# A change to a kernel

A Trainium2 kernel in raw Bass. Each change is traced through the code before it is run; then its result is given, and at the end why.

## The inputs

From the reference program:

~~~python
kernel_name = 'mk_cond_resid_d4_seqx_r8_958dd9'
~~~

The reference program's inputs, by name, type and shape:

~~~text
x: float32 [128, 32, 256]
itok_B_1_198: int32 [128]
itok_Bx257_0_4111: int32 [128, 257]
itok_B_37_3939: int32 [128]
itok_B_0_6: int32 [128]
itok_B_0_7: int32 [128]
fside_8xS_0: float32 [8, 32]
L0_cond_weights: float32 [200, 32, 32]
L1_cond_Wq: float32 [256, 256]
L1_cond_Wk: float32 [128, 256]
L1_cond_Wv: float32 [128, 256]
L1_cond_Wo: float32 [256, 256]
L1_cond_q_norm_scale: float32 [32]
L1_cond_k_norm_scale: float32 [32]
L1_cond_k_blocks: float32 [4112, 4, 16, 32]
L1_cond_v_blocks: float32 [4112, 4, 16, 32]
L2_cond_W: float32 [256, 256]
L2_cond_A: float32 [8, 16, 256]
L2_cond_Bm: float32 [8, 256, 16]
L2_cond_scalings: float32 [8]
L3_cond_weights: float32 [8, 32, 32]
~~~

## The kernel

This version passes the check below. Parts that the changes do not touch are left out, as marked.

~~~python
import numpy as np
import concourse.bass as bass
from concourse import mybir
from contextlib import ExitStack
F32 = mybir.dt.float32
I32 = mybir.dt.int32
ALU = mybir.AluOpType
ACT = mybir.ActivationFunctionType
AX = mybir.AxisListType
P = 128
B, T, D = 128, 32, 256
ROWS = B * T
BPT = P // T
TILES = ROWS // P
G, GSZ, HD = 4, 2, 32
# ... lines 16 to 18 left out
BLK = 16
# ... lines 20 to 22 left out
SCALE = 256.0 ** -0.5
EPS = 1e-6
THETA = 10000.0
ROW_G = BLK * HD
ROW_B = G * ROW_G
WS = 3
NW = B * WS
RS = 11
RSP = 12
KEYS = RS * BLK
KC = KEYS // 2
PH = 4
PB = B // PH
PROWS = PB * T
UROWS = PROWS // 2
OFFS = WINDOW + BLK - 2
# ... lines 39 to 56 left out
def build(nc, a):
    ctx = ExitStack()
    with ctx:
        def sb(name, shape, dt=F32):
            return ctx.enter_context(nc.sbuf_tensor(name, shape, dt))
        def sem(name):
            return ctx.enter_context(nc.semaphore(name))
        def dram(name, shape, dt=F32):
            return nc.dram_tensor(name, shape, dt, kind="Internal").ap()
# ... lines 66 to 69 left out
        v_by_block = a["L1_cond_v_blocks"].rearrange("n g o d -> n (g o d)")
        w0_by_b = dram("w0_by_b", [B, T * T])
        w3_by_b = dram("w3_by_b", [B, T * T])
        b3_by_b = dram("b3_by_b", [B, T])
        writer_keys = dram("writer_keys", [NW])
# ... lines 75 to 81 stand in the diff
        k_slots = dram("k_slots", [2, B * RSP], I32)
        v_slots = dram("v_slots", [2, B * G * RSP], I32)
        ident = sb("ident", [P, P])
        wqkv = sb("wqkv", [P, 2, 512])
        woT = sb("woT", [P, GSZ, D])
# ... lines 87 to 93 stand in the diff
        b3_all = sb("b3_all", [P, TILES])
        tables = sb("tables", [P, 2, TILES, HD])
        q_area = sb("q_area", [P, 2048])
        q_tables = q_area[:, :].rearrange("p (a i d) -> p a i d", a=2, i=TILES)
        k_perm = [[t.rearrange("p a b -> p (a b)").rearrange("p (o e) -> p o e", o=BLK // 2) for t in two]
                  for two in ((tables[:, 0], tables[:, 1]), (spare[:, :].rearrange("p (a b) -> p a b", a=2), wqkv[:, :, 0:512]))]
        gain = sb("gain", [P, 2, HD])
        mask_wide = sb("mask_wide", [P, KEYS + OFFS])
        mask_at = sb("mask_at", [1, B], I32)
        eps_t = sb("eps_t", [P, 1])
        slot_idx = sb("slot_idx", [P, PH, 2 * 3 + 2 * RSP], I32)
        slot_now = sb("slot_now", [P, 2 * 3 + 2 * RSP], I32)
        kv_col = sb("kv_col", [P, 8], I32)
        cols = sb("cols", [P, 16])
# ... lines 108 to 110 left out
        arena = sb("arena", [P, 25600])
# ... lines 112 to 114 left out
        back_kv = arena[:, 12288:24576].rearrange("p (j o n e) -> p j n o e", j=WS, o=BLK, n=2)
# ... lines 116 to 119 left out
        kT = arena[:, 11776:17408].rearrange("p (b k) -> p b k", b=PB)
# ... lines 121 to 162 left out
        table_i = sb("table_i", [P, NBLK], I32)
        kv_bc_i = sb("kv_bc_i", [P, 2, B], I32)
        r_int = sb("r_int", [P, 2 * RSP + 2 * G * RSP], I32)
        n_idx_bc = sb("n_idx_bc", [P, B], I32)
        def cut(at, n):
            return ring[:, at:at + n]
        PAIR = 2 * P
        PAIRS = TILES // 2
# ... lines 171 to 178 stand in the diff
        sq = [cut(2560 + 512 * s, 512) for s in range(2)]
# ... lines 180 to 186 stand in the diff
        since_w = cut(7776, 2 * B)
        angle = cut(2560, 512).rearrange("p (i f) -> p i f", i=TILES)
        turn_a = cut(3072, 512).rearrange("p (i f) -> p i f", i=TILES)
        turn_b = cut(3584, 512).rearrange("p (i f) -> p i f", i=TILES)
        turn_c = cut(4096, 512).rearrange("p (i f) -> p i f", i=TILES)
        pos_f = cut(2080, 32)
        inv_f = cut(2112, 16)
        gathered = [cut(0, 1024), cut(6656, 1024)]
        gathered_b = cut(5632, 32)
        PR = 4
        shifted = [cut(352 * s, 352).rearrange("p (j k) -> p j k", j=2) for s in range(3)]
        probs = [cut(1056 + 352 * s, 352).rearrange("p (j k) -> p j k", j=2) for s in range(PR)]
        normed = [cut(2464 + 352 * s, 352).rearrange("p (j k) -> p j k", j=2) for s in range(PR)]
        pT = [cut(3872 + 512 * s, 512) for s in range(2)]
        masks = [cut(4896 + KEYS * s, KEYS) for s in range(8)]
        x3 = [cut(6304 + 256 * s, 256) for s in range(2)]
        o_t = [cut(6816 + 256 * s, 256) for s in range(2)]
# ... lines 204 to 210 stand in the diff
        names = """weights_in qkv_in const_in table_in kv_in idx_in w0_gath w3_gath w0_eye w3_eye w0_out w3_out w0_in w3_in b3_in
# ... lines 212 to 223 stand in the diff
        def rounds(do, last):
            for r in range(last):
                do(r, r % 4, lambda lo, hi=99: lo <= r < hi)
        def phases(eng, do):
            do(0, False, True)
# ... lines 229 to 240 left out
        for oc in range(2):
            for h in range(GSZ):
                wtr.append((wo_p[:, oc, h, :],
                            woT[:, h, oc * P:oc * P + P], False))
            for c in range(2):
                wtr.append((w_n[:, oc, c * P:c * P + P], wT[:, c, oc * P:oc * P + P], False))
            wtr.append((a_n[:, oc * P:oc * P + P], aT[:, oc, :], False))
            wtr.append((bm_n[:, oc].rearrange("p n r -> p (n r)"), bT[:, oc * P:oc * P + P], False))
# ... lines 249 to 255 stand in the diff
            for dst, src in ((table_i[:, :], a["itok_Bx257_0_4111"]),
                             (kv_col[:, 0:1], a["itok_B_37_3939"].rearrange("(b o) -> b o", o=1))):
                sp.dma_start(dst, src).then_inc(S["table_in"], 16)
            lens = a["itok_B_37_3939"].rearrange("(o b) -> o b", o=1)
            sp.dma_start(kv_bc_i[:, 0, :], lens.broadcast_to([P, B])).then_inc(S["kv_in"], 16)
            for dst, src in ((wq_n, a["L1_cond_Wq"].rearrange("(c p) d -> p c d", p=P)),
                             (wk_n, a["L1_cond_Wk"]), (wv_n, a["L1_cond_Wv"])):
                sp.dma_start(dst, src).then_inc(S["qkv_in"], 16)
            sp.wait_ge(S["dve_tab"], 1)
            sp.dma_start(writer_keys.rearrange("(j b) -> b j", j=WS), wkey, allow_slow_non_contiguous=True).then_inc(S["keys_out"], 16)
            sp.wait_ge(S["keys_out"], 16)
            sp.dma_start(wkey_bc, writer_keys.rearrange("(o w) -> o w", o=1).broadcast_to([P, NW])).then_inc(S["keys_back"], 16)
            def a1(r, s4, on):
                if on(0, PAIRS):
                    if on(4):
                        sp.wait_ge(S["l0_done"], r - 3)
                    sp.dma_start(xt[s4], x_rows[PAIR * r:PAIR * r + PAIR, :].rearrange("(i p) d -> p i d", p=P)
                                 ).then_inc(S[f"xt_in{s4}"], 16)
                if on(3, PAIRS + 3):
                    here = r - 3
                    sp.wait_ge(S["x1_ready"], r - 2)
                    sp.dma_start(x1_T.rearrange("c p r -> p c r")[:, :, PAIR * here:PAIR * here + PAIR], x1t[here % 2]
                                 ).then_inc(S[f"x1_out{here % 2}"], 16)
                if r == 2:
                    for dst, src in ((wo_n, a["L1_cond_Wo"].rearrange("(c p) d -> p c d", p=P)),
# ... lines 281 to 284 left out
                        sp.dma_start(dst, src).then_inc(S["weights_in"], 16)
            rounds(a1, PAIRS + 3)
            for s in range(2):
                sp.wait_ge(S[f"x1_out{s}"], 16 * (PAIRS // 2))
            def a2(r, s4, on):
                if on(0, PAIRS):
                    if on(4):
                        sp.wait_ge(S["q_done"], r - 3)
                    elif on(2):
                        sp.wait_ge(S["kv_done"], PAIRS)
                    sp.dma_start(x1q[s4], x1_T.rearrange("c p r -> p c r")[:, :, PAIR * r:PAIR * r + PAIR]
                                 ).then_inc(S[f"x1_in{s4}"], 16)
                if r == 3:
                    sp.wait_ge(S["w3_out"], 32)
                    sp.dma_start(b3_all[:, :], b3_by_b.rearrange("(i j) d -> (j d) i", j=BPT), allow_slow_non_contiguous=True).then_inc(S["b3_in"], 16)
# ... lines 300 to 307 stand in the diff
            def load_w3(ph):
                for j in range(BPT):
                    sp.dma_start(w3_bd[T * j:T * j + T, :, T * j:T * j + T],
                                 w3_by_b.rearrange("(i j) (t d) -> j t i d", j=BPT, d=T)[j][:, bass.ds(ph * 8, 8), :]
                                 ).then_inc(S["w3_in"], 16)
            def store(ph, i):
# ... lines 314 to 321 stand in the diff
                             ).then_inc(S[f"x1_unit{half}"], 16)
            def phase(ph, later, more):
                if later:
                    sp.wait_ge(S["x3_done"], 8 * ph - 4)
                load_x1(ph, 0)
                if later:
                    for i in range(4, 8):
                        store(ph - 1, i)
                    sp.wait_ge(S["x3_done"], 8 * ph)
                load_x1(ph, 1)
                if later:
                    sp.wait_ge(S["l3_done"], 8 * ph)
                else:
# ... lines 335 to 350 stand in the diff
            for i in range(4, 8):
                store(PH - 1, i)
            for s in range(2):
                sp.wait_ge(S[f"out_done{s}"], 16 * PH * 4)
        @block.gpsimd
        def _(pool):
            g = nc.gpsimd
            steps = [0]
            def link(ins):
                ins.then_inc(S["pool_step"], 1)
                steps[0] += 1
                pool.wait_ge(S["pool_step"], steps[0])
# ... lines 363 to 365 left out
            g.iota(kv_col[:, 1:2], pattern=[[0, 1]], base=0, channel_multiplier=1).then_inc(S["pool_const"], 1)
            for f in range(HD // 2):
                g.memset(inv_f[:, f:f + 1], float(INV_FREQ[f])).then_inc(S["pool_const"], 1)
            g.memset(eps_t[:, :], EPS).then_inc(S["pool_const"], 1)
# ... lines 370 to 376 left out
            link(g.affine_select(out=ident[:, :], in_=ident[:, :], compare_op=ALU.not_equal, fill=1.0, base=0,
                                 pattern=[[-1, P]], channel_multiplier=1))
# ... lines 379 to 401 left out
            def slots_out(n):
# ... lines 403 to 406 left out
            def slots_back(n):
                pool.wait_ge(S["slots_out"], 32 * n + 32)
                pool.dma_start(slot_idx[:, :, 3 * n:3 * n + 3],
                               k_slots[n].rearrange("(h p u) -> p h u", p=P, u=3)).then_inc(S["slots_back"], 16)
                pool.dma_start(slot_idx[:, :, 6 + RSP * n:6 + RSP * n + RSP],
                               v_slots[n].rearrange("(h p r) -> p h r", p=P, r=RSP)).then_inc(S["slots_back"], 16)
            NG = 3 + RS
            def gather(n, i, idx):
                done = ("orig_in", "merged_in")[n]
                if i < 3:
                    g.indirect_dma_start(k_raw[:, i].rearrange("p g o d -> p (g o d)"), None, (k_by_block, merged_k)[n],
                                         bass.IndirectOffsetOnAxis(ap=idx[:, 3 * n + i:3 * n + i + 1], axis=0),
                                         bounds_check=(CACHE, NW)[n] - 1, oob_is_err=False).then_inc(S[done], 16)
                else:
                    r = i - 3
                    c = 6 + RSP * n + r
                    g.indirect_dma_start(v_raw[:, ROW_G * r:ROW_G * (r + 1)], None, (v_by_head, merged_v_by_head)[n],
                                         bass.IndirectOffsetOnAxis(ap=idx[:, c:c + 1], axis=0),
                                         bounds_check=(CACHE, NW)[n] * G - 1, oob_is_err=False).then_inc(S[done], 16)
            slots_out(0)
            pool.wait_ge(S["weights_in"], 16 * 5)
            for oc in range(2):
                g.tensor_tensor(w_n[:, oc, oc * P:oc * P + P], w_n[:, oc, oc * P:oc * P + P], ident[:, :], op=ALU.add
                                ).then_inc(S["w_eye"], 1)
                for h in range(GSZ):
                    g.tensor_copy(wo_p[:, oc, h, :].rearrange("p (g d) -> p g d", g=G),
                                  wo_n[:, oc, :].rearrange("p (g h d) -> p g h d", g=G, h=GSZ)[:, :, h, :]).then_inc(S["w_eye"], 1)
            pool.wait_ge(S["w3_gath"], 32)
            for j in range(BPT):
                m = mask_wide[T * j:T * j + T, :]
                link(g.memset(m, 0.0))
                link(g.affine_select(out=m, in_=m, compare_op=ALU.is_ge, fill=NEG, base=OFFS,
# ... lines 439 to 445 stand in the diff
                pool.wait_ge(S["rows_ready"], r + 1)
                pool.wait_ge(S["v_copied"], r + 1)
                for i in range(2):
                    g.indirect_dma_start(block_rows, bass.IndirectOffsetOnAxis(ap=row_idx[:, 2 * r + i:2 * r + i + 1], axis=0),
# ... lines 450 to 484 stand in the diff
            def phase(ph, later, more):
                for b in range(PB + 1):
                    if b < PB:
                        if b >= 8:
                            pool.wait_ge(S["shifted_done"], 2 * (ph * PB + b - 7))
                        elif later:
                            pool.wait_ge(S["shifted_done"], 2 * (ph * PB))
                        at = pool.value_load(mask_at[0:1, bass.ds(ph * PB + b, 1)], min_val=0, max_val=OFFS)
                        g.tensor_tensor(masks[b % 8], mask_wide[:, bass.ds(at, KEYS)],
                                        cols[:, 15:16].broadcast_to([P, KEYS]), op=ALU.add).then_inc(S["mask_ready"], 1)
                    if more and b >= 1:
                        if b == 1:
                            for half in range(2):
                                pool.wait_ge(S[f"k_sorted{half}"], 3 * ph + 3)
# ... lines 499 to 508 left out
                        if b == 2 + NG:
                            pool.wait_ge(S["orig_in"], 16 * NG * (ph + 2))
# ... lines 511 to 515 left out
        def _(pe):
            mm = nc.tensor.matmul
# ... lines 518 to 525 left out
            def a1(r, s4, on):
                s = s4 % 2
                if on(0, PAIRS):
# ... lines 529 to 531 left out
                    for i in range(2):
                        for c in range(2):
                            last = mm(bank[s][:, c * PAIR + i * P:c * PAIR + i * P + P], xt[s4][:, i, c * P:c * P + P],
                                      w0_bd[r // 8][:, (2 * r + i) % 16, :], start=True, stop=True)
                    last.then_inc(S["l0_done"], 1)
                if on(1, PAIRS + 1):
# ... lines 538 to 541 left out
                    for i in range(2):
                        for c in range(2):
                            last = mm(bank[2 + (r - 1) % 4][:, i * 256:i * 256 + 256], x1t[1 - s][:, c, i * P:i * P + P],
# ... lines 545 to 548 left out
                    nc.tensor.transpose(bank[7][0:T, 0:B], row_to, ident[:, :]).then_inc(S["idx_turned"], 1)
# ... lines 550 to 560 left out
            def a2(r, s4, on):
                s = s4 % 2
                if on(0, PAIRS):
# ... lines 564 to 569 left out
                    for i in range(2):
                        for c in range(2):
                            last = mm(bank[2 + s4][:, i * 256:i * 256 + 256], x1q[s4][:, c, i * P:i * P + P],
                                      wqkv[:, c, 0:D], start=c == 0, stop=c == 1)
                    last.then_inc(S["q_done"], 1)
                if on(2, PAIRS + 2):
# ... lines 576 to 580 left out
                    for h in range(GSZ):
                        for i in range(2):
                            last = nc.tensor.transpose(bank[6 + s][:, h * PAIR + i * P:h * PAIR + i * P + P],
# ... lines 584 to 586 left out
            def finish(w, piece, first):
                unit, half, turn = w
                r0 = UROWS * half
                what, q = piece
                if what == "y":
# ... lines 592 to 596 left out
                    for h in range(GSZ):
                        last = mm(bank[5 + q][:, :], woT[:, h, q * P:q * P + P], oT_ph[:, h, r0:r0 + UROWS],
                                  start=h == 0, stop=h == GSZ - 1)
                    last.then_inc(S["y_done"], 1)
                elif what == "lo":
                    pe.wait_ge(S["y_moved"], 2 * unit + 2)
                    for c in range(2):
                        last = mm(bank[5][:, :], aT[:, c, :], xT_ph[:, c, r0:r0 + UROWS], start=c == 0, stop=c == 1)
                    last.then_inc(S["lo_done"], 1)
                elif what == "x3":
# ... lines 607 to 612 left out
                    mm(bank[6][:, 0:D], low[:, q * P:q * P + P], bT[:, :], start=False, stop=True).then_inc(S["x3_done"], 1)
                else:
                    pe.wait_ge(S["x3_moved"], 4 * unit + q + 1)
                    pe.wait_ge(S["w3_in"], 16 * BPT * turn)
                    if q or not first:
                        pe.wait_ge(S["l3_moved"], 4 * unit + q)
                    mm(bank[7][:, 0:D], w3_bd[:, 4 * half + q, :], x3[q % 2], start=True, stop=True).then_inc(S["l3_done"], 1)
            def transpose_keys(ph, u, later):
                if u == 0 and later:
                    pe.wait_ge(S["shifted_done"], 2 * (ph * PB))
                for half in range(2):
                    pe.wait_ge(S[f"k_sorted{half}"], 3 * ph + u + 1)
                for n in range(4 * u, 4 * u + 4):
                    if n >= 2:
                        pe.wait_ge(S[f"ktr_moved{n % 2}"], 6 * ph + n // 2)
                    for o in range(4):
                        last = nc.tensor.transpose(bank[n % 2][:, o * P:o * P + P], k_perm[u % 2][(n % 4) // 2][:, 4 * (n % 2) + o, :], ident[:, :])
                    last.then_inc(S["ktr_done"], 1)
            def phase(ph, later, more):
                pe.wait_ge(S["merged_in"], 16 * (3 + RS) * (ph + 1))
                for half in range(2):
                    pe.wait_ge(S[f"ktr_moved{half}"], 6 * ph + 6)
# ... lines 635 to 650 stand in the diff
                            c, d4 = n // 8, n % 8
                            if n >= 3:
                                pe.wait_ge(S[f"vtr_moved{(n - 3) % 2}"], 8 * ph + (n - 3) // 2 + 1)
                            elif later:
                                pe.wait_ge(S["pt_moved"], ph * PB)
                                pe.wait_ge(S["o_moved"], 4 * ph)
                            for d in range(4):
                                dd = 4 * d4 + d
                                last = nc.tensor.transpose(bank[2 + n % 3][0:KC, d * P:d * P + P],
                                                           v_raw[:, c * KC * HD + dd:(c + 1) * KC * HD:HD], ident[:, :])
                            last.then_inc(S["vtr_done"], 1)
                    b = step - LAG
                    if 0 <= b < PB:
                        pe.wait_ge(S["norm_done"], 2 * (ph * PB + b + 1))
                        if b >= 2:
                            pe.wait_ge(S["pt_moved"], ph * PB + b - 1)
                        elif b == 0:
                            pe.wait_ge(S["vtr_moved0"], 8 * ph + 8)
                            pe.wait_ge(S["vtr_moved1"], 8 * ph + 8)
                        for c in range(2):
                            for j in range(2):
                                last = nc.tensor.transpose(bank[2 + b % 2][0:KC, (2 * c + j) * P:(2 * c + j + 1) * P],
                                                           normed[b % PR][:, j, c * KC:c * KC + KC], ident[:, :])
                        last.then_inc(S["pt_done"], 1)
                    b = step - LAG - 1
                    if b >= 0:
                        pe.wait_ge(S["pt_moved"], ph * PB + b + 1)
                        if b % 8 == 0 and (later or b):
                            pe.wait_ge(S["o_moved"], 4 * ph + b // 8)
                        for c in range(2):
                            for g in range(G):
                                last = mm(bank[4][HD * g:HD * g + HD, (b % 8) * 64:(b % 8) * 64 + 64],
# ... lines 683 to 697 left out
        def _(dve):
            v = nc.vector
            steps = [0]
            def link(ins):
                ins.then_inc(S["dve_pre"], 1)
                steps[0] += 1
                dve.wait_ge(S["dve_pre"], steps[0])
# ... lines 705 to 766 left out
            for j in range(WS):
                link(v.tensor_scalar(same_key, wkey_bc, wblk[:, j:j + 1], None, ALU.is_equal))
                v.scalar_tensor_tensor(later_key, order_bc, own_w[:, j:j + 1], same_key, ALU.is_gt, ALU.mult
                                       ).then_inc(S["key_step"], 1)
                v.tensor_tensor_reduce(out=scrap, in0=same_key, in1=order_bc, scale=1.0, scalar=0.0, op0=ALU.mult, op1=ALU.max,
                                       accum_out=limits[:, 2, j:j + 1]).then_inc(S["key_step"], 1)
                dve.wait_ge(S["key_step"], 4 * j + 2)
                v.tensor_tensor_reduce(out=scrap[:, 0:2 * B], in0=later_key[:, 0:2 * B], in1=since_w, scale=1.0, scalar=0.0,
                                       op0=ALU.mult, op1=ALU.max, accum_out=limits[:, 0, j:j + 1]).then_inc(S["key_step"], 1)
                v.tensor_tensor_reduce(out=scrap[:, 2 * B:], in0=later_key[:, 2 * B:], in1=m_bc, scale=1.0, scalar=0.0,
                                       op0=ALU.mult, op1=ALU.max, accum_out=limits[:, 1, j:j + 1]).then_inc(S["key_step"], 1)
                dve.wait_ge(S["key_step"], 4 * j + 4)
            v.tensor_tensor(steps_j, limits[:, :, 1:3], limits[:, :, 0:2], op=ALU.subtract).then_inc(S["key_step"], 1)
# ... lines 780 to 783 left out
            link(v.scalar_tensor_tensor(at_o, past2, -float(BLK), at_o, ALU.mult, ALU.add))
            dve.wait_ge(S["key_step"], 4 * WS + 1)
            for n, t in enumerate((until, since, to_w)):
                link(v.tensor_scalar(t, past1, steps_j[:, n, 0:1], limits[:, n, 0:1], ALU.mult, ALU.add))
                link(v.scalar_tensor_tensor(t, past2, steps_j[:, n, 1:2], t, ALU.mult, ALU.add))
            link(v.tensor_tensor(until, until, at_o, op=ALU.add))
            link(v.tensor_scalar(until, until, float(BLK) - 0.5, float(BIG), ALU.is_gt, ALU.mult))
            link(v.tensor_tensor(since, since, at_o, op=ALU.is_gt))
            link(v.scalar_tensor_tensor(until, since, float(BIG), until, ALU.mult, ALU.add))
# ... lines 793 to 799 stand in the diff
                    o, m = 16 * half, 16 - 16 * half
                    for part, at in ((0, o), (1, m)):
                        link(v.tensor_tensor(out_t[:, part, :, o:o + 16], tables[:, part, :, o:o + 16], gain_b(at), op=ALU.mult))
            dve.wait_ge(S["act_pre"], 4)
            put_gain(0, q_tables)
            put_gain(1, tables)
            def match_step(n):
                link(v.scalar_tensor_tensor(scrap, wkey_bc, read_blk[:, n:n + 1], order_bc, ALU.is_equal, ALU.mult))
# ... lines 808 to 810 left out
            def scale_heads(ps, heads, rs, chain):
                v.tensor_tensor(by_head(nrm, heads), ps,
                                rs.rearrange("p (i h) -> p i h", i=2)[:, :, :, None].broadcast_to([P, 2, heads, HD]),
                                op=ALU.mult).then_inc(S[chain], 1)
            def rotate_heads(heads, table, at, chain):
                v.tensor_tensor(by_head(rot_c, heads), by_head(nrm, heads),
                                table[:, 0, at, :][:, :, None, :].broadcast_to([P, 2, heads, HD]), op=ALU.mult).then_inc(S[chain], 1)
# ... lines 818 to 822 left out
            def a1(r, s4, on):
# ... lines 824 to 828 left out
                if on(2, PAIRS + 2):
                    base = 5 * (r - 2)
# ... lines 831 to 837 left out
                        v.tensor_copy(row_idx[T * j:T * j + T, :], bank[7][0:T, j:B:BPT]).then_inc(S["idx_ready"], 1)
# ... lines 839 to 860 left out
            def a2(r, s4, on):
# ... lines 862 to 866 left out
                if on(2, PAIRS + 2):
                    base = 5 * (r - 2)
# ... lines 869 to 886 left out
            def finish(w, piece, first):
                unit, half, batch0, turn = w
                r0 = UROWS * half
                what, q = piece
                if what == "y":
                    dve.wait_ge(S[f"x1_unit{half}"], 16 * turn)
                    dve.wait_ge(S["y_done"], 2 * unit + q + 1)
                    v.tensor_tensor(xT_ph[:, q, r0:r0 + UROWS], bank[5 + q][:, :], xT_ph[:, q, r0:r0 + UROWS],
                                    op=ALU.add).then_inc(S["y_moved"], 1)
                elif what == "lo":
# ... lines 897 to 899 left out
                    v.tensor_tensor(low[:, :].rearrange("p (b t) -> p b t", t=T),
                                    bank[5][:, :].rearrange("p (b t) -> p b t", t=T),
                                    adapt[:, bass.ds(batch0, 16)][:, :, None].broadcast_to([P, 16, T]),
                                    op=ALU.mult).then_inc(S["lo_moved"], 1)
            def sort_keys(ph, u, later):
# ... lines 905 to 910 left out
                v.tensor_copy(k_perm[u % 2][0].rearrange("p o (g d) -> p o g d", g=G),
                     k_raw[:, u, :, 0:8, :].rearrange("p g o d -> p o g d")).then_inc(S["k_sorted1"], 1)
            def move_keys(ph, u, later):
                if u == 0 and later:
                    dve.wait_ge(S["s_done"], ph * PB)
                q = 4 if u < 2 else 3
                for o4 in (1, 3):
                    n = 4 * u + o4
                    dve.wait_ge(S["ktr_done"], 12 * ph + n + 1)
# ... lines 920 to 942 stand in the diff
                            dve.wait_ge(S["exp_done"], 2 * (ph * PB + b - 2))
                        elif later:
# ... lines 945 to 951 stand in the diff
                        for n in range(sum(VTR[:step]), sum(VTR[:step + 1])):
                            if n % 2:
                                c, d4 = n // 8, n % 8
                                dve.wait_ge(S["vtr_done"], 16 * ph + n + 1)
                                if later and n == 1:
                                    dve.wait_ge(S["av_done"], ph * PB)
                                v.tensor_copy(vK[0:KC, c, 4 * d4:4 * d4 + 4, :].rearrange("p d n -> p (d n)"), bank[2 + n % 3][0:KC, :]
                                              ).then_inc(S["vtr_moved1"], 1)
                    b = step - 1
                    if 0 <= b < PB:
                        dve.wait_ge(S["exp_done"], 2 * (ph * PB + b + 1))
                        v.reciprocal(p_inv[:, 2 * b:2 * b + 2], p_sum[:, 2 * b:2 * b + 2]).then_inc(S["inv_done"], 1)
                        dve.wait_ge(S["inv_done"], ph * PB + b + 1)
                        if b >= PR:
                            dve.wait_ge(S["pt_done"], ph * PB + b - PR + 1)
                        elif later:
                            dve.wait_ge(S["pt_done"], ph * PB)
                        for j in range(2):
                            v.tensor_scalar(normed[b % PR][:, j, :], probs[b % PR][:, j, :], p_inv[:, 2 * b + j:2 * b + j + 1], 1.0,
                                            ALU.mult, ALU.mult).then_inc(S["norm_done"], 1)
                    b = step - LAG - 1
                    if b >= 0 and b % 8 == 7:
                        i8 = b // 8
                        dve.wait_ge(S["av_done"], ph * PB + b + 1)
                        if later:
                            dve.wait_ge(S["y_done"], 4 * ph - 2 + 2 * (i8 // 2))
                        v.tensor_copy(oT_ph[:, :, 256 * i8:256 * i8 + 256].rearrange("p h (b t) -> p b h t", b=8),
                                      bank[4][:, :].rearrange("p (b h t) -> p b h t", b=8, h=GSZ)).then_inc(S["o_moved"], 1)
                    if later and step - 1 in PIECES:
                        finish((2 * ph - 1, 1, ph * PB - 16, ph), PIECES[step - 1], False)
                    if step - 1 - UNIT_AT in PIECES:
# ... lines 983 to 990 stand in the diff
            sort_keys(0, 1, False)
            move_keys(0, 0, False)
# ... lines 993 to 999 stand in the diff
        @block.scalar
        def _(act):
            s_ = nc.scalar
            for n, name in enumerate(("itok_B_1_198", "itok_B_0_7")):
                act.dma_start(idx_cols[:, n:n + 1], a[name].rearrange("(b o) -> b o", o=1)).then_inc(S["idx_in"], 16)
            ones = lambda n: a[n].rearrange("(o d) -> o d", o=1)
            act.dma_start(gain[:, 0, :], ones("L1_cond_q_norm_scale").broadcast_to([P, HD])).then_inc(S["const_in"], 16)
            act.dma_start(gain[:, 1, :], ones("L1_cond_k_norm_scale").broadcast_to([P, HD])).then_inc(S["const_in"], 16)
# ... lines 1008 to 1011 left out
            s_.activation(gathered[0][:, 0::T + 1], gathered[0][:, 0::T + 1], ACT.Identity, bias=1.0).then_inc(S["w0_eye"], 1)
# ... lines 1013 to 1016 left out
            for j in range(BPT):
                for h in range(2):
                    act.dma_start(w0_bd[h][T * j:T * j + T, :, T * j:T * j + T],
                                  w0_by_b.rearrange("(h i j) (t d) -> h j t i d", j=BPT, h=2, d=T)[h, j]).then_inc(S["w0_in"], 16)
            act.wait_ge(S["angles_ready"], 2)
            s_.activation(tables[:, 1, :, 0:16], turn_b, ACT.Sin, scale=-1.0).then_inc(S["act_pre"], 1)
            s_.activation(tables[:, 1, :, 16:32], turn_b, ACT.Sin).then_inc(S["act_pre"], 1)
            for half in range(2):
                s_.activation(tables[:, 0, :, 16 * half:16 * half + 16], turn_c, ACT.Sin).then_inc(S["act_pre"], 1)
# ... lines 1026 to 1047 left out
            def a1(r, s4, on):
# ... lines 1049 to 1053 left out
                if on(2, PAIRS + 2):
                    ps = bank[2 + (s4 - 2) % 4][:, :].rearrange("p (i n) -> p i n", i=2)
                    if r == 2:
                        act.wait_ge(S["base_sorted"], 2 * len(BASE))
                    s_.activation(kv_o[r - 2][:, :, KV:2 * KV], ps[:, :, KV:2 * KV], ACT.Copy).then_inc(S["v_copied"], 1)
# ... lines 1059 to 1063 left out
                if on(0, PAIRS):
                    act.wait_ge(S["l0_done"], r + 1)
# ... lines 1066 to 1068 left out
                    s_.activation(x1t[s].rearrange("p c r -> p (c r)"), bank[s][:, :], ACT.Copy).then_inc(S["x1_ready"], 1)
                if on(1, PAIRS + 1):
                    act.wait_ge(S["kv_done"], r)
                    if on(3):
                        act.wait_ge(S["ms_done"], r - 2)
                    ps = bank[2 + (s4 - 1) % 4][:, :].rearrange("p (i n) -> p i n", i=2)
                    s_.activation(sq[1 - s][:, 0:2 * KV].rearrange("p (i n) -> p i n", i=2), ps[:, :, 0:KV], ACT.Square
                                  ).then_inc(S["sq_done"], 1)
# ... lines 1077 to 1096 stand in the diff
                        act.wait_ge(S["dve_q"], 5 * (r - 4) + 1)
                    else:
                        act.wait_ge(S["dve_a"], 5 * PAIRS)
                    s_.activation(rtmp[s], ssum[s], ACT.Sqrt, scale=1.0 / HD, bias=eps_t[:, 0:1]).then_inc(S["qsqrt_done"], 1)
                if on(0, PAIRS):
# ... lines 1102 to 1106 left out
                    s_.activation(sq[s], bank[2 + s4][:, :], ACT.Square).then_inc(S["qsq_done"], 1)
                if on(3, PAIRS + 3):
                    act.wait_ge(S["qtr_done"], r - 2)
                    here = (s4 - 3) % 4
                    if r == 3:
# ... lines 1112 to 1118 stand in the diff
                unit, q0 = w
                what, q = piece
                if what == "x3":
                    act.wait_ge(S["x3_done"], 4 * unit + q + 1)
                    if q > 1 or not first:
                        act.wait_ge(S["l3_done"], 4 * unit + q - 1)
                    s_.activation(x3[q % 2], bank[6][:, 0:D], ACT.Copy).then_inc(S["x3_moved"], 1)
                elif what == "l3":
# ... lines 1127 to 1131 left out
            def sort_keys(ph, u, later):
# ... lines 1133 to 1138 left out
                s_.activation(k_perm[u % 2][1].rearrange("p o (g d) -> p o g d", g=G),
                     k_raw[:, u, :, 8:16, :].rearrange("p g o d -> p o g d"), ACT.Copy).then_inc(S["k_sorted0"], 1)
            def move_keys(ph, u, later):
                if u == 0 and later:
                    act.wait_ge(S["s_done"], ph * PB)
# ... lines 1144 to 1214 left out
~~~

## The check

Each version is built for the chip and then run in the instruction-level simulator with its race detector on. The run must end, and the outputs must be finite and agree with the reference within bounds. A version can fail by a data race, a semaphore race, a deadlock, NaN or inf, wrong values, a read of memory that it has not written, or a refusal by the build. The simulator fills memory that was never written with NaN and refuses most reads of bytes that still belong to an earlier tile.

## Change 1, to the kernel above

~~~diff
--- before.py
+++ after.py
@@ -75,7 +75,7 @@
         block_rows = dram("block_rows", [NW * BLK, 2 * KV])
         block_rows_by_b = block_rows.rearrange("(b j o) e -> j b (o e)", j=WS, o=BLK)
         x1_T = dram("x1_T", [2, P, ROWS])
-        q_T = dram("q_T", [GSZ, P, ROWS])
+        q_T = dram("q_T", [P, GSZ * ROWS])
         merged_k = dram("merged_k", [NW, ROW_B])
         merged_v = dram("merged_v", [NW, ROW_B])
         merged_v_by_head = merged_v.rearrange("n (g e) -> (n g) e", g=G)
@@ -87,7 +87,6 @@
         wT = sb("wT", [P, 2, D])
         aT = sb("aT", [P, 2, P])
         bT = sb("bT", [P, D])
-        head_scale = sb("head_scale", [P, G])
         adapt = sb("adapt", [P, B])
         spare = sb("spare", [P, 1024])
         w3_bd = sb("w3_bd", [P, 8, P])
@@ -171,8 +170,8 @@
         xt = [t.rearrange("p (i d) -> p i d", i=2) for t in (spare[:, 0:512], spare[:, 512:1024], arena[:, 24576:25088], arena[:, 25088:25600])]
         qT_ph = sb("qT_ph", [P, GSZ, PROWS])
         xT_ph = sb("xT_ph", [P, 2, PROWS])
-        spread_k = [qT_ph[:, :, :].rearrange("p a b -> p (a b)")] + [arena[:, at:at + ROW_B] for at in (12288, 16384)]
-        spread_v = [xT_ph[:, :, :].rearrange("p a b -> p (a b)")] + [arena[:, at:at + ROW_B] for at in (14336, 18432)]
+        spread = [[t.rearrange("p a b -> p (a b)") for t in (qT_ph[:, :, :], xT_ph[:, :, :])]
+                  ] + [[arena[:, at + ROW_B * n:at + ROW_B * (n + 1)] for n in range(2)] for at in (12288, 16384)]
         w0_bd = [t.rearrange("p a b -> p (a b)").rearrange("p (i n) -> p i n", n=P) for t in (qT_ph[:, :, :], xT_ph[:, :, :])]
         x1t = [cut(1536 + 512 * s, 512).rearrange("p (c r) -> p c r", c=2) for s in range(2)]
         x1q = [cut(at, 512).rearrange("p (c r) -> p c r", c=2) for at in (0, 512, 1536, 2048)]
@@ -180,7 +179,7 @@
         nrm, rot_c, rot_s = (cut(at, 512) for at in (3584, 4608, 5120))
         kv_o = [arena[:, 12288 + 512 * s:12800 + 512 * s].rearrange("p (i n) -> p i n", i=2) for s in range(PAIRS)]
         q_o = [cut(5632 + 512 * s, 512).rearrange("p (i n) -> p i n", i=2) for s in range(2)]
-        qt = [cut(at, 512).rearrange("p (h r) -> p h r", h=GSZ) for at in (6656, 7168, 1024, 4096)]
+        qt = [cut(at, 512) for at in (6656, 7168, 1024, 4096)]
         ssum = [cut(7680 + 16 * s, 16) for s in range(2)]
         rstd = [cut(7712 + 16 * s, 16) for s in range(2)]
         rtmp = [cut(7744 + 16 * s, 16) for s in range(2)]
@@ -204,7 +203,7 @@
         neg_max = cut(7840, 64)
         p_sum = cut(7904, 64)
         p_inv = cut(7968, 64)
-        q_bd = [q_area[:, 1024 * s:1024 * s + 1024].rearrange("p (b g n) -> p b g n", b=BPT, g=G) for s in range(2)]
+        q_heads = qT_ph[:, :, :].rearrange("p a b -> p (a b)")
         oT_ph = small[:, 0:GSZ * PROWS].rearrange("p (h r) -> p h r", h=GSZ)
         low = small[:, GSZ * PROWS:GSZ * PROWS + 512]
         bank = [ctx.enter_context(nc.psum_tensor(f"bank{i}", [P, 512], F32)) for i in range(8)]
@@ -212,12 +211,12 @@
             w0_clear w3_clear row_const tab_const pool_const ident_ready pool_step held wtr_done wtr_moved w_eye dve_pre
             angles_ready act_pre dve_tab keys_out keys_back xt_in0 xt_in1 xt_in2 xt_in3 l0_done x1_ready x1_out0 x1_out1
             kv_done sq_done ms_done sqrt_done v_copied dve_a rows_ready reader_step rows_out
-            key_step idx_sent idx_turned idx_ready base_sorted base_out rows_in0 rows_in1 rows_in2 k_spread v_spread
+            key_step idx_sent idx_turned idx_ready base_sorted base_out rows_in0 rows_in1 rows_in2 spread_done
             slots_made x1_in0 x1_in1 x1_in2 x1_in3 q_done qsq_done
             qms_done qsqrt_done dve_q q_ready qtr_done qt_ready qt_out0 qt_out1 qt_out2 qt_out3 blk_in0 blk_in2
-            merged_k_out merged_v_out slots_out slots_back q_in0 q_in1 x1_unit0 x1_unit1
+            merged_out slots_out slots_back q_in0 q_in1 x1_unit0 x1_unit1
             orig_in merged_in slots_now k_sorted0 k_sorted1 ktr_done ktr_moved0 ktr_moved1 vtr_done vtr_moved0
-            vtr_moved1 qbd_ready mask_ready s_done shifted_done exp_done inv_done norm_done pt_done pt_moved av_done
+            vtr_moved1 mask_ready s_done shifted_done exp_done inv_done norm_done pt_done pt_moved av_done
             o_moved y_done y_moved lo_done lo_moved x3_done x3_moved l3_done l3_moved out_done0 out_done1""".split()
         S = {n: sem(n) for n in names}
         block = ctx.enter_context(nc.Block())
@@ -249,7 +248,7 @@
         NWT = len(wtr)
         NQKV = 8
         BASE = (0, 2)
-        SPREAD_AT = 3
+        SPREAD_AT = 5
         WTR_AT = 4
         @block.sync
         def _(sp):
@@ -300,8 +299,7 @@
                 if on(6, PAIRS + 6):
                     here = r - 6
                     sp.wait_ge(S["qt_ready"], r - 5)
-                    sp.dma_start(q_T.rearrange("h p r -> p h r")[:, :, PAIR * here:PAIR * here + PAIR], qt[here % 4]
-                                 ).then_inc(S[f"qt_out{here % 4}"], 16)
+                    sp.dma_start(q_T[:, GSZ * PAIR * here:GSZ * PAIR * (here + 1)], qt[here % 4]).then_inc(S[f"qt_out{here % 4}"], 16)
             rounds(a2, PAIRS + 6)
             for s in range(4):
                 sp.wait_ge(S[f"qt_out{s}"], 16 * (PAIRS // 4))
@@ -314,8 +312,8 @@
                 sp.wait_ge(S["l3_moved"], 8 * ph + i + 1)
                 sp.dma_start(out_rows[bass.ds(ph * PROWS + i * P, P), :], o_t[i % 2]).then_inc(S[f"out_done{i % 2}"], 16)
             def load_q(ph, half):
-                sp.dma_start(qT_ph[:, :, half * UROWS:(half + 1) * UROWS],
-                             q_T.rearrange("h p r -> p h r")[:, :, bass.ds(ph * PROWS + half * UROWS, UROWS)]).then_inc(S[f"q_in{half}"], 16)
+                sp.dma_start(q_heads[:, GSZ * UROWS * half:GSZ * UROWS * (half + 1)],
+                             q_T[:, bass.ds(ph * (GSZ * PROWS) + half * (GSZ * UROWS), GSZ * UROWS)]).then_inc(S[f"q_in{half}"], 16)
             def load_x1(ph, half):
                 sp.dma_start(xT_ph[:, :, half * UROWS:(half + 1) * UROWS],
                              x1_T.rearrange("c p r -> p c r")[:, :, bass.ds(ph * PROWS + half * UROWS, UROWS)]
@@ -335,16 +333,15 @@
                     sp.wait_ge(S["w3_clear"], 1)
                 load_w3(ph)
                 if more:
-                    sp.wait_ge(S["qbd_ready"], 8 * ph + 4)
+                    sp.wait_ge(S["s_done"], ph * PB + 16)
                     load_q(ph + 1, 0)
                 for i in range(3):
                     store(ph, i)
                 if more:
-                    sp.wait_ge(S["qbd_ready"], 8 * ph + 8)
+                    sp.wait_ge(S["s_done"], ph * PB + PB)
                     load_q(ph + 1, 1)
                 store(ph, 3)
-            sp.wait_ge(S["merged_k_out"], 16 * WS)
-            sp.wait_ge(S["merged_v_out"], 16 * WS)
+            sp.wait_ge(S["merged_out"], 32 * WS)
             load_q(0, 0)
             load_q(0, 1)
             phases(sp, phase)
@@ -439,7 +436,6 @@
                                      pattern=[[-1, KEYS + OFFS]], channel_multiplier=1))
                 link(g.affine_select(out=m, in_=m, compare_op=ALU.is_ge, fill=NEG, base=WINDOW - 1 - OFFS,
                                      pattern=[[1, KEYS + OFFS]], channel_multiplier=-1))
-            slots_back(0)
             pool.wait_ge(S["idx_ready"], BPT)
             pool.wait_ge(S["base_out"], 16 * WS)
             for r in range(PAIRS):
@@ -450,35 +446,23 @@
                                          kv_o[r][:, i, :], None, bounds_check=NW * BLK - 1, oob_is_err=False
                                          ).then_inc(S["rows_out"], 16)
                 if r == 0:
-                    link(g.memset(head_scale[:, :], SCALE))
-                    link(g.affine_select(out=head_scale[:, :], in_=head_scale[:, :], compare_op=ALU.is_ge, fill=0.0, base=0,
-                                         pattern=[[-T, BPT]], channel_multiplier=1))
-                    link(g.affine_select(out=head_scale[:, :], in_=head_scale[:, :], compare_op=ALU.is_ge, fill=0.0, base=T - 1,
-                                         pattern=[[T, BPT]], channel_multiplier=-1))
                     g.memset(cols[:, 15:16], 0.0).then_inc(S["pool_const"], 1)
                     g.memset(w3_bd[:, :, :], 0.0).then_inc(S["w3_clear"], 1)
-                    pool.wait_ge(S["slots_back"], 32)
-                if r < NG:
-                    gather(0, r, slot_idx[:, 0, :])
+                if r == 1:
+                    slots_back(0)
             slots_out(1)
             pool.wait_ge(S["rows_out"], 16 * TILES)
             pool.wait_ge(S["wtr_done"], NWT)
             for j in range(WS):
                 pool.dma_start(back_all[:, j, :], block_rows_by_b[j]).then_inc(S[f"rows_in{j}"], 16)
-            slots_back(1)
-            pool.wait_ge(S["l0_done"], PAIRS)
-            for j in range(WS):
-                pool.wait_ge(S[f"rows_in{j}"], 16)
-                if j:
-                    pool.wait_ge(S["k_spread"], j)
-                g.tensor_copy(spread_v[j].rearrange("p (g o d) -> p g o d", g=G, o=BLK),
-                              back_kv[:, j, 1, :, :].rearrange("p o (g d) -> p g o d", g=G)).then_inc(S["v_spread"], 1)
-                pool.wait_ge(S["v_spread"], j + 1)
-                pool.dma_start(merged_v.rearrange("(b j) e -> j b e", j=WS)[j], spread_v[j]).then_inc(S["merged_v_out"], 16)
+            pool.wait_ge(S["slots_back"], 32)
+            for i in range(NG):
+                gather(0, i, slot_idx[:, 0, :])
+                if i == 3:
+                    slots_back(1)
             pool.wait_ge(S["slots_back"], 64)
             pool.wait_ge(S["orig_in"], 16 * NG)
-            pool.wait_ge(S["merged_k_out"], 16 * WS)
-            pool.wait_ge(S["merged_v_out"], 16 * WS)
+            pool.wait_ge(S["merged_out"], 32 * WS)
             for i in range(NG):
                 gather(1, i, slot_idx[:, 0, :])
             pool.wait_ge(S["qtr_done"], PAIRS)
@@ -635,16 +619,14 @@
                 for step in range(STEPS):
                     b = step
                     if b < PB:
-                        if b % BPT == 0:
-                            pe.wait_ge(S["qbd_ready"], 8 * ph + b // BPT + 1)
-                        if b >= 2:
-                            pe.wait_ge(S["shifted_done"], 2 * (ph * PB + b - 1))
-                        elif later:
-                            pe.wait_ge(S["shifted_done"], 2 * (ph * PB))
-                        for j in range(2):
-                            last = mm(bank[b % 2][:, 256 * j:256 * j + KEYS],
-                                      q_bd[(b // BPT) % 2][:, b % BPT, 2 * j:2 * j + 2, :].rearrange("p g q -> p (g q)"),
-                                      kT[:, b, :], start=True, stop=True)
+                        if b % 16 == 0:
+                            pe.wait_ge(S[f"q_in{b // 16}"], 16 * (ph + 1))
+                        if b or later:
+                            pe.wait_ge(S["shifted_done"], 2 * (ph * PB + b))
+                        for g in range(G):
+                            last = mm(bank[g // 2][64 * (g % 2):64 * (g % 2) + 64, 0:KEYS],
+                                      q_heads[HD * g:HD * g + HD, 64 * b:64 * b + 64], kT[HD * g:HD * g + HD, b, :],
+                                      start=True, stop=True)
                         last.then_inc(S["s_done"], 1)
                     if step < len(VTR):
                         for n in range(sum(VTR[:step]), sum(VTR[:step + 1])):
@@ -793,7 +775,8 @@
             link(v.scalar_tensor_tensor(row_to, to_w, float(BLK), at_o, ALU.mult, ALU.add))
             v.scalar_tensor_tensor(row_to, until, -float(BLK), row_to, ALU.add, ALU.add).then_inc(S["idx_sent"], 1)
             dve.wait_ge(S["const_in"], 16 * 4)
-            link(v.tensor_scalar(gain[:, :, :], gain[:, :, :], 1.0, None, ALU.add))
+            link(v.tensor_scalar(gain[:, 0, :], gain[:, 0, :], 1.0, SCALE, ALU.add, ALU.mult))
+            link(v.tensor_scalar(gain[:, 1, :], gain[:, 1, :], 1.0, None, ALU.add))
             def put_gain(n, out_t):
                 gain_b = lambda o: gain[:, n, None, o:o + 16].broadcast_to([P, TILES, 16])
                 for half in range(2):
@@ -920,23 +903,10 @@
                     v.tensor_copy(
                         kT[:, :, u * 64:u * 64 + 16 * q].rearrange("p b (r o) -> p b r o", o=BLK)[:, :, :, 4 * o4:4 * o4 + 4],
                         bank[n % 2][:, :].rearrange("p (o b r) -> p b r o", o=4, r=4)[:, :, 0:q, :]).then_inc(S["ktr_moved1"], 1)
-            def expand(ph, q4):
-                if q4 % 4 == 0:
-                    dve.wait_ge(S[f"q_in{q4 // 4}"], 16 * (ph + 1))
-                if q4 >= 2:
-                    dve.wait_ge(S["s_done"], ph * PB + BPT * (q4 - 1))
-                for g in range(G):
-                    last = v.tensor_scalar(
-                        q_bd[q4 % 2][:, :, g, :].rearrange("p b (h t) -> p b h t", h=GSZ),
-                        qT_ph[:, :, P * q4:P * q4 + P].rearrange("p h (b t) -> p b h t", b=BPT),
-                        head_scale[:, g:g + 1], None, ALU.mult)
-                last.then_inc(S["qbd_ready"], 1)
             def phase(ph, later, more):
                 for step in range(STEPS + 1):
                     b = step
                     if b < PB:
-                        if b % BPT == 1 and b // BPT + 1 < PB // BPT:
-                            expand(ph, b // BPT + 1)
                         dve.wait_ge(S["s_done"], ph * PB + b + 1)
                         dve.wait_ge(S["mask_ready"], ph * PB + b + 1)
                         if b >= 3:
@@ -945,7 +915,7 @@
                             dve.wait_ge(S["exp_done"], 2 * (ph * PB))
                         hold(dve)
                         for j in range(2):
-                            v.tensor_tensor_reduce(out=shifted[b % 3][:, j, :], in0=bank[b % 2][:, 256 * j:256 * j + KEYS],
+                            v.tensor_tensor_reduce(out=shifted[b % 3][:, j, :], in0=bank[j][:, 0:KEYS],
                                                    in1=masks[b % 8], scale=-1.0, scalar=3.0e38, op0=ALU.add, op1=ALU.min,
                                                    accum_out=neg_max[:, 2 * b + j:2 * b + j + 1]).then_inc(S["shifted_done"], 1)
                     if step < len(VTR):
@@ -983,8 +953,6 @@
                         finish((2 * ph, 0, ph * PB, ph + 1), PIECES[step - 1 - UNIT_AT], not later)
                     if more and 0 <= step - PB + 1 < 3:
                         sort_keys(ph + 1, step - PB + 1, True)
-                    if more and step == PB:
-                        expand(ph + 1, 0)
                     if more and 0 <= step - PB < 3:
                         move_keys(ph + 1, step - PB, True)
             sort_keys(0, 0, False)
@@ -993,7 +961,6 @@
             sort_keys(0, 2, False)
             move_keys(0, 1, False)
             move_keys(0, 2, False)
-            expand(0, 0)
             phases(dve, phase)
             for step in sorted(PIECES):
                 finish((2 * PH - 1, 1, B - 16, PH), PIECES[step], False)
@@ -1077,20 +1044,20 @@
                 if NQKV <= NQKV + r - WTR_AT - 1 < NWT:
                     move_weight(NQKV + r - WTR_AT - 1)
             rounds(a1, PAIRS + 2)
-            def spread_keys(j):
+            def spread_rows(j, n):
                 act.wait_ge(S[f"rows_in{j}"], 16)
-                if j:
-                    act.wait_ge(S["v_spread"], j)
-                s_.activation(spread_k[j].rearrange("p (g o d) -> p g o d", g=G, o=BLK),
-                              back_kv[:, j, 0, :, :].rearrange("p o (g d) -> p g o d", g=G), ACT.Copy).then_inc(S["k_spread"], 1)
-                act.wait_ge(S["k_spread"], j + 1)
-                act.dma_start(merged_k.rearrange("(b j) e -> j b e", j=WS)[j], spread_k[j]).then_inc(S["merged_k_out"], 16)
+                if j == 0 and n == 0:
+                    act.wait_ge(S["l0_done"], PAIRS)
+                if j and n == 0:
+                    act.wait_ge(S["spread_done"], 2 * j)
+                s_.activation(spread[j][n].rearrange("p (g o d) -> p g o d", g=G, o=BLK),
+                              back_kv[:, j, n, :, :].rearrange("p o (g d) -> p g o d", g=G), ACT.Copy).then_inc(S["spread_done"], 1)
+                act.wait_ge(S["spread_done"], 2 * j + n + 1)
+                act.dma_start((merged_k, merged_v)[n].rearrange("(b j) e -> j b e", j=WS)[j], spread[j][n]).then_inc(S["merged_out"], 16)
             def a2(r, s4, on):
                 s = s4 % 2
-                if r == SPREAD_AT:
-                    act.wait_ge(S["l0_done"], PAIRS)
-                if SPREAD_AT <= r < SPREAD_AT + WS:
-                    spread_keys(r - SPREAD_AT)
+                if SPREAD_AT <= r < SPREAD_AT + 2 * WS:
+                    spread_rows((r - SPREAD_AT) // 2, (r - SPREAD_AT) % 2)
                 if on(2, PAIRS + 2):
                     act.wait_ge(S["qms_done"], r - 1)
                     if on(4):
@@ -1112,7 +1079,8 @@
                         act.wait_ge(S["w3_out"], 32)
                     if on(7):
                         act.wait_ge(S[f"qt_out{here}"], 4 * (r - 3 - here))
-                    s_.activation(qt[here].rearrange("p h r -> p (h r)"), bank[7 - s][:, :], ACT.Copy).then_inc(S["qt_ready"], 1)
+                    s_.activation(qt[here].rearrange("p (b h t) -> p b h t", h=GSZ, t=T),
+                                  bank[7 - s][:, :].rearrange("p (h b t) -> p b h t", h=GSZ, t=T), ACT.Copy).then_inc(S["qt_ready"], 1)
             rounds(a2, PAIRS + 3)
             act.wait_ge(S["b3_in"], 16)
             def finish(w, piece, first):
~~~

### Trace

1. The diff in order:
   - `q_T` becomes `[P, 4096*2]`.
   - `head_scale` is removed.
   - `spread_k`/`spread_v` become `spread[j][n]`.
   - `qt` is flat, 512 wide. `q_bd` is replaced by `q_heads`, a view of `qT_ph`.
   - `spread_done` and `merged_out` replace four semaphores. `qbd_ready` is removed.
   - `SPREAD_AT` goes from 3 to 5.
   - SP's q_T store and `load_q` change, as do its waits on `s_done` and `merged_out`.
   - Pool: `slots_back(0)` moves to r==1, gathers of n=0 move after the row loads, and the V spread is removed.
   - PE: four K=32 score matmuls into banks 0 and 1.
   - DVE: the gain takes SCALE, `expand` is removed, and scores are read from `bank[j]`.
   - ACT: `spread_rows` takes K and V, and the `qt` copy permutes.

2. Layout of q. ROWS is 4096, TILES 32, PAIRS 16, PAIR 256 rows or 8 batches. PE transposes put `bank[6 + s]` columns at `h*256 + i*128`, which is (h b t) with h=2, b=8, t=32. ACT writes "p (b h t)", so a batch takes 64 columns. Round `here` stores columns 512*here to 512*here+512. Here=15 ends at 8192, the full width. `load_q` takes `ph*2048 + half*1024`, 1024 wide, or 16 batches. At ph=3, half=1 that is 7168 to 8192. PE reads `64*b`; b=0 gives 0:64, b=17 gives 1088:1152 in half 1, b=31 ends at 2048. The indices agree.

3. Does the new product equal the old? Removed `head_scale` kept partitions 32g to 32g+31 for column g, so group g lives on those partitions. The new slices `HD*g:HD*g+HD` of q and `kT` select the same rows. Old output partitions for j were (g q) over g = 2j, 2j+1. New g=0,1 go to bank 0 at 0 and 64, and g=2,3 to bank 1 at 0 and 64. DVE reads `bank[j][:, 0:KEYS]`, so row order and count, 176 columns, match. Each write is 704 bytes in a 2 KiB bank.

4. Is the scale kept? `gain[:, 0, :]` becomes (w+1)/16 and `gain[:, 1, :]` becomes w+1, both linked before `put_gain`. `put_gain(0, q_tables)` multiplies both cosine and sine parts by gain 0. Rotation is linear in both, so q carries 1/16 exactly once, as `head_scale` gave it.

5. Legality of the matmuls. Row starts are 0, 32, 64, 96 and column starts 0 or 64, and lhsT and rhs start on the same partition. The Trainium skill's tensor-engine page accepts row positions 0/32/64/96 taken from operand starts. Output is fp32 in PSUM. `start=True, stop=True` each time means nothing accumulates, so cleared bits of another quadrant cost nothing.

6. Can row tiles collide in one bank? g=0 and g=1 are different row tiles, both writing bank 0, with nothing between them. The PSUM page measures the error for different row tiles on one bank × 32-partition quadrant, but also quotes the vendor's broader sentence about one bank. g=0 writes quadrants 0 and 1, g=1 quadrants 2 and 3, and bank 1 splits likewise. By the measured rule these are disjoint; by the broader sentence some risk stays. `last.then_inc` sits on g=3; the tensor-engine page states matmuls end in program order, so `s_done` covers all four.

7. Reuse of banks 0 and 1. For batch b PE waits `shifted_done >= 2*(ph*PB+b)`: b=1 needs 2, b=31 needs 62, and ph=1, b=0 needs 64. Both reads of the previous batch are then over. At ph=0, b=0 the banks last held key transposes, closed by `ktr_moved{half}` at 6.

8. Does the tighter wait deadlock? PE step b needs DVE `shifted(b-1)`, so DVE must finish step b-2. That step needs exp(b-3), V transposes PE issued by step b-2, and `av_done` for b-2-LAG-1, issued by PE in step b-2. None needs PE step b. PE's `finish` placement is in unprinted lines; DVE's use of step-1 gives it slack on the printed side.

9. What did `qbd_ready` also order? The phase-0 `shifted[2]` at ring 704:1056 overlaps `qt[2]` at 1024:1536, still being stored by SP. Now SP waits all `qt_out` at 64, then loads q. PE waits `q_in0 >= 16`, and DVE waits `s_done`. The chain is intact. For V transposes into bank 2, the q rows there were consumed before `q_ready`, which preceded the q transposes, and `k_sorted1` and `ktr_moved1` come later from DVE.

10. Overwriting q. `load_q(ph+1, 0)` waits `s_done >= 32ph+16`, the last reader being b=15; half 1 waits 32ph+32. PE's next `q_in0` wait is 16*(ph+2). Store 3 now waits until all scores exist. Its slot is next used by i=5, which belongs to unit 1 and runs in the next phase, so no circle forms.

11. Spread buffers. Row j of `back_kv` occupies 4096 columns: 12288, 16384, 20480. `spread[1]` covers 12288:16384, all of j=0; ACT waits `spread_done >= 2`, both j=0 reads. `spread[2]` covers 16384:20480, guarded by 4. `spread[0]` covers `qT_ph` and `xT_ph`, which held `w0_bd`; ACT waits `l0_done >= 16` first. Each DMA waits 2j+n+1, giving 1 to 6. Six DMAs give 96 = `32 * WS`, and both waiters use that total. Rounds 5 to 10 run inside the 19 of a2.

12. Pool order. `slots_back(0)` at r=1 waits `slots_out >= 32` before `slots_out(1)` issues. The wait on `slots_back >= 32` precedes `slots_back(1)`, so no increments mix. Gathers of n=0 read columns 0:3 and 6:17, while `slots_back(1)` writes 3:6 and 18:30. Gather n=1 waits `orig_in >= 224` and `merged_out >= 96`. ACT's round 5 needs `rows_in0`, issued before pool waits on `merged_out`; a later SPREAD_AT only adds room. The removed links used a running count, so later links stay consistent.

13. Weighing: no missing order, count or index error appears. The riskiest access is the pair of row tiles in bank 0, closed by disjoint partitions `64 * (g % 2)` under the measured quadrant rule. Next is the `qt[2]` overlap, closed by `pe.wait_ge(S[f"q_in{b // 16}"], 16 * (ph + 1))`. The forecast is a pass, with a bank conflict as the main alternative.

Verdict before the run: it passes the check (chance of passing: 77 in 100).

### Result

The version failed with a data race.

~~~text
RaceCondition: Single-core race (core 0)
READ(cols) without proper synchronization with prior op WRITE(cols) which is Pool instruction #66, but this READ is only synchronized with Pool instructions through #63.
Prior Instruction I-526 :  PL Memset out=[dt.float32@cols_set+15:[[16, 128], [1, 1]]] mode=Const constant=0  update:S[pool_const]++1
Current Instruction I-760 :  PL TensorTensor out=[dt.float32@ring_set+4896:[[8032, 128], [1, 176]]] in=[dt.float32@mask_wide_set:R[Pool_tmp_763][[318, 128], [1, 176]], dt.float32@cols_set+15:[[16, 128], [0, 176]]] op=AluOpType.add  update:S[mask_ready]++1
~~~

## Trying a fix

The message sets Pool's write of `cols` at offset 15, the memset #66 that raises `pool_const`, against Pool's first mask `TensorTensor`, which reads that column and is ordered only behind Pool through #63. The printed memset `g.memset(cols[:, 15:16], 0.0)` is not a `link`, and no later printed Pool wait names `pool_const` or `w3_clear`. Before the change the V spread followed it on Pool: each `g.tensor_copy` raised `v_spread`, and Pool waited for `j + 1`, so the memset was closed by a later Pool completion. The change deleted that loop. The remaining waits count DMAs or other engines' work. Pool needs one wait on its own completion at or after the memset. The next instruction clears `w3_bd` and raises `w3_clear` to 1; waiting there covers both memsets and leaves the `pool_const` total alone, which unprinted waits may count.

~~~diff
--- before.py
+++ after.py
@@ -449,4 +449,5 @@
                     g.memset(cols[:, 15:16], 0.0).then_inc(S["pool_const"], 1)
                     g.memset(w3_bd[:, :, :], 0.0).then_inc(S["w3_clear"], 1)
+                    pool.wait_ge(S["w3_clear"], 1)
                 if r == 1:
                     slots_back(0)
~~~

The `w3_bd` memset completes only after every Pool core has done its share of the `cols` memset before it, so the new wait orders every mask read. Its producer stands directly in front of it on Pool, so it cannot deadlock, and no count or space total changes. The remaining risk is a fault hidden behind this early race, chiefly the score matmuls of two row tiles in one bank or an ordering in left-out lines. A pass is likely. Chance of passing: 80 in 100.

The patched version passed the check.

The pass confirms that a Pool wait on `w3_clear` orders the `cols` memset before the mask adds, and that no further fault shows in this check; the patched version was not run on a chip. It cures the reported race and keeps the whole change. It gives up Pool's freedom to issue round 1 while the `w3_bd` memset is still running. The run does not prove the row tiles sharing a bank safe on hardware. That `w3_clear` has no other increment rests on left-out lines, though SP's printed wait for 1 fits.

## Why change 1 failed

The rule, as the race detector applies it, is that Pool program order alone does not order a write before a later read on Pool; a wait on a Pool completion at or after the write does, directly or through another engine or a DMA that itself waited for one. Between the memset and the first mask add, the passing kernel's only printed direct wait of that kind was the one in the V spread.

The Trainium skill's GPSIMD page names the hazard for partitions that a different core wrote. Here both operands start at partition 0 and span 128, so each core reads what it wrote itself. By that page a chip would probably be unharmed.

The trace in hindsight. Step 12 failed. It covered Pool, yet said of the removed code only "The removed links used a running count, so later links stay consistent." That checks the counter value and not what the removed waits ordered. Step 1 noted "the V spread is removed" but no step listed `pool.wait_ge(S["v_spread"], j + 1)` as a lost wait of Pool on Pool.

The memset of `cols[:, 15:16]` stands in the same hunk as the removed links. Following it forward through the printed lines shows waits on `rows_ready`, `v_copied`, `slots_out`, `rows_out`, `wtr_done`, `slots_back`, `orig_in`, `merged_out` and `qtr_done`, then a mask add that for b=0 in phase 0 waits on nothing more. Step 13 then wrongly stated that no missing order appears, and ranked the row tiles and `qt[2]` as the riskiest places. The message names neither, and the patched version keeps both.

To carry over. When a change moves work off Pool, list each deleted wait on Pool's own completions, direct or through another engine, and check which earlier Pool writes it also covered for later Pool reads, even writes whose own semaphore Pool never waits on.
